# A change to a kernel

A Trainium2 kernel in Tile for eight cores. Each change is traced through the code before it is run; then its result is given, and at the end why.

## The reference

~~~python
import numpy as np
import jax
import jax.numpy as jnp
def _softmax(x, axis=-1):
    return jax.nn.softmax(x, axis=axis)
def _gelu(x):
    return jax.nn.gelu(x, approximate=True)
def _silu(x):
    return jax.nn.silu(x)
def _sigmoid(x):
    return jax.nn.sigmoid(x)
def _layernorm(x, axis=-1, eps=1e-5):
    m = jnp.mean(x, axis=axis, keepdims=True)
    v = jnp.var(x, axis=axis, keepdims=True)
    return (x - m) / jnp.sqrt(v + eps)
def _scatter_add(tgt, idx, src, axis=0):
    return tgt.at[idx].add(src)
def _segment_sum(src, seg, n):
    return jax.ops.segment_sum(src, seg, n)
kernel_name = 'mk_conv_preact_d1_conv_nchw256_8b64b0'
def setup_float32(seed: int = 0):
    np.random.seed(seed)
    _w = jnp.asarray
    def _rec_inputs():
        import jax
        import jax.numpy as jnp
        _gk = jax.random.key(0)
        x = 7.22e-05 + 1 * jax.random.normal(jax.random.fold_in(_gk, 1), (32, 256, 32, 32), jnp.float32)
        return x
    x = _rec_inputs()
    def _L0_conv_setup():
        import jax, jax.numpy as jnp
        import numpy as np
        N_HEADS = 8
        EMBED_C = 256
        OUT_C = 256
        MASK_CENTER = True
        def _to_multihead(t):
            B, C, S = t.shape
            return jnp.transpose(t.reshape(B, N_HEADS, C // N_HEADS, S), (0, 1, 3, 2))
        key = jax.random.key(0)
        ks = jax.random.split(key, 5)
        B, C, H, W = (32, 256, 32, 32)
        x = jax.random.normal(ks[0], (B, C, H, W), dtype=jnp.float32)
        s = 1.0 / np.sqrt(C)
        q_w = jax.random.normal(ks[1], (EMBED_C, C), dtype=jnp.float32) * s
        q_b = jax.random.normal(ks[2], (EMBED_C,), dtype=jnp.float32) * s
        kv_w = jax.random.normal(ks[3], (EMBED_C + OUT_C, C), dtype=jnp.float32) * s
        kv_b = jax.random.normal(ks[4], (EMBED_C + OUT_C,), dtype=jnp.float32) * s
        return {'x': x, 'q_w': q_w, 'q_b': q_b, 'kv_w': kv_w, 'kv_b': kv_b}
    _L0_conv_all = _L0_conv_setup()
    _L0_conv_in = {k: v for k, v in _L0_conv_all.items() if k in ('q_w', 'q_b', 'kv_w', 'kv_b', )}
    del _L0_conv_all
    return {
        "x": x,
        "L0_conv_q_w": _L0_conv_in["q_w"],
        "L0_conv_q_b": _L0_conv_in["q_b"],
        "L0_conv_kv_w": _L0_conv_in["kv_w"],
        "L0_conv_kv_b": _L0_conv_in["kv_b"],
    }
def reference_float32(x, L0_conv_q_w, L0_conv_q_b, L0_conv_kv_w, L0_conv_kv_b):
    import jax
    import jax.numpy as jnp
    def _L0_conv_ref(x, q_w, q_b, kv_w, kv_b):
        import jax, jax.numpy as jnp
        import numpy as np
        N_HEADS = 8
        EMBED_C = 256
        OUT_C = 256
        MASK_CENTER = True
        def _to_multihead(t):
            B, C, S = t.shape
            return jnp.transpose(t.reshape(B, N_HEADS, C // N_HEADS, S), (0, 1, 3, 2))
        B, C, H, W = x.shape
        S = H * W
        xf = x.reshape(B, C, S)
        q = jnp.einsum('oc,bcs->bos', q_w, xf) + q_b[None, :, None]
        kv = jnp.einsum('oc,bcs->bos', kv_w, xf) + kv_b[None, :, None]
        k, v = (kv[:, :EMBED_C], kv[:, EMBED_C:])
        q = _to_multihead(q)
        k = _to_multihead(k)
        v = _to_multihead(v)
        dk = k.shape[-1]
        mask = jnp.tril(jnp.ones((S, S), dtype=x.dtype), -int(MASK_CENTER))
        scores = jnp.einsum('bhqd,bhkd->bhqk', q, k) / jnp.sqrt(jnp.asarray(dk, x.dtype))
        scores = jnp.where(mask == 0, jnp.asarray(-10000.0, x.dtype), scores)
        attn = jax.nn.softmax(scores, axis=-1)
        attn = jnp.where(mask == 0, jnp.asarray(0.0, x.dtype), attn)
        out = jnp.einsum('bhqk,bhkd->bhqd', attn, v)
        out = jnp.transpose(out, (0, 1, 3, 2)).reshape(B, OUT_C, H, W)
        return out
    def _gn(v, G=32, eps=1e-5):
        B_, C_, H_, W_ = v.shape
        g = v.reshape(B_, G, C_ // G, H_, W_)
        m = jnp.mean(g, axis=(2, 3, 4), keepdims=True)
        s = jnp.var(g, axis=(2, 3, 4), keepdims=True)
        return ((g - m) / jnp.sqrt(s + eps)).reshape(v.shape)
    def _ln_c(v, eps=1e-6):
        m = jnp.mean(v, axis=1, keepdims=True)
        s = jnp.var(v, axis=1, keepdims=True)
        return (v - m) / jnp.sqrt(s + eps)
    def _ln_t(v, eps=1e-5):
        m = jnp.mean(v, axis=-1, keepdims=True)
        s = jnp.var(v, axis=-1, keepdims=True)
        return (v - m) / jnp.sqrt(s + eps)
    def _to_tokens(v):
        B_, C_, H_, W_ = v.shape
        return v.reshape(B_, C_, H_ * W_).transpose(0, 2, 1)
    def _from_tokens(t, like):
        B_, C_, H_, W_ = like.shape
        return t.transpose(0, 2, 1).reshape(B_, C_, H_, W_)
    x = x + _L0_conv_ref(_gn(x), L0_conv_q_w, L0_conv_q_b, L0_conv_kv_w, L0_conv_kv_b)
    return x
def setup_inputs():
    return {k: jnp.asarray(v).astype(jnp.bfloat16) for k, v in setup_float32(0).items()}
def reference(**inputs):
    out = reference_float32(**{k: v.astype(jnp.float32) for k, v in inputs.items()})
    return jax.tree.map(lambda v: v.astype(jnp.bfloat16), out)
~~~

## The kernel

This version passes the check below.

~~~python
import concourse.bass as bass
import concourse.tile as tile
from concourse import mybir
BF = mybir.dt.bfloat16
F32 = mybir.dt.float32
ALU = mybir.AluOpType
ACTF = mybir.ActivationFunctionType
def input_shard_spec():
    return {"x": (("core_a", "core_b", "hbm"), None, None, None)}
def kernel(tc, ins, outs):
    nc = tc.nc
    x = ins["x"]
    out = outs[0]
    NI = x.shape[0]
    S = 1024
    CH = 256
    NC = S // CH
    xv = x[:, :, :, :].rearrange("b (t p) h w -> b p t (h w)", p=128)
    ov = out[:, :, :, :].rearrange("(r b) (t p) h w -> b t p r (h w)", b=NI, p=128)
    scale = 1.0 / float(32.0) ** 0.5
    from contextlib import ExitStack
    with ExitStack() as es:
        cpool = es.enter_context(tc.sbuf_pool(name="const", bufs=1))
        rpool = es.enter_context(tc.sbuf_pool(name="recv", bufs=1))
        xpool = es.enter_context(tc.sbuf_pool(name="x", bufs=1))
        qkv = es.enter_context(tc.sbuf_pool(name="qkv", bufs=2))
        ppool = es.enter_context(tc.sbuf_pool(name="p", bufs=7))
        wk = es.enter_context(tc.sbuf_pool(name="wk", bufs=2))
        sps = es.enter_context(tc.psum_pool(name="sps", bufs=3))
        ops = es.enter_context(tc.psum_pool(name="ops", bufs=2))
        recv = [[rpool.tile([128, 8, S], BF, name=f"rv{b}_{t}") for t in range(2)] for b in range(NI)]
        cc = es.enter_context(
            tc.collective(
                replica_groups=[list(range(8))],
                shared_outs=[recv[b][t][:] for b in range(NI) for t in range(2)],
                sems=2 * NI - 1 + NC,
            )
        )
        xt = []
        for b in range(NI):
            xt.append(xpool.tile([128, 2, S], BF, name=f"x{b}"))
        nc.sync.dma_start(out=xt[0][:, 0, :], in_=xv[0][:, 0, :])
        nc.scalar.dma_start(out=xt[0][:, 1, :], in_=xv[0][:, 1, :])
        wq = ppool.tile([128, 2, 256], BF, name="wq", tag="pt")
        nc.sync.dma_start(out=wq[:], in_=ins["L0_conv_q_w"][:, :].rearrange("(t p) c -> p t c", p=128))
        wkv = ppool.tile([128, 4, 256], BF, name="wkv", tag="pt")
        nc.sync.dma_start(out=wkv[:], in_=ins["L0_conv_kv_w"][:, :].rearrange("(t p) c -> p t c", p=128))
        bqk = cpool.tile([128, 4], BF, name="bqk")
        nc.sync.dma_start(out=bqk[:, 0:2], in_=ins["L0_conv_q_b"][:].rearrange("(t p) -> p t", p=128))
        nc.sync.dma_start(out=bqk[:, 2:4], in_=ins["L0_conv_kv_b"][0:256].rearrange("(t p) -> p t", p=128))
        bv1 = cpool.tile([1, 256], BF, name="bv1")
        nc.sync.dma_start(out=bv1[:], in_=ins["L0_conv_kv_b"][256:512].rearrange("(o c) -> o c", o=1))
        for b in range(1, NI):
            nc.sync.dma_start(out=xt[b][:], in_=xv[b])
        E = mybir.EngineType
        es.enter_context(tc.manual_schedule(engines={E.PE, E.DVE, E.Activation, E.Pool}))
        ones = cpool.tile([128, 128], BF, name="ones")
        nc.vector.memset(ones[:], 1.0)
        wact = cpool.tile([128, 1], F32, name="wact")
        nc.scalar.activation(wact[:], ones[:, 0:1], ACTF.Exp)
        ident = cpool.tile([128, 128], BF, name="ident")
        nc.gpsimd.affine_select(out=ident[:], in_=ones[:, :128], pattern=[[-1, 128]], compare_op=ALU.is_equal,
                                fill=0.0, base=0, channel_multiplier=1)
        gmat = cpool.tile([128, 128], F32, name="gmat")
        nc.vector.memset(gmat[:], 0.125)
        nc.gpsimd.affine_select(out=gmat[:], in_=gmat[:], pattern=[[-8, 16], [0, 8]], compare_op=ALU.is_ge,
                                fill=0.0, base=0, channel_multiplier=1)
        nc.gpsimd.affine_select(out=gmat[:], in_=gmat[:], pattern=[[8, 16], [0, 8]], compare_op=ALU.is_ge,
                                fill=0.0, base=7, channel_multiplier=-1)
        neghalf = cpool.tile([128, 2], F32, name="neghalf")
        nc.vector.memset(neghalf[:], -0.5)
        wT = cpool.tile([128, 2, 768], BF, name="wT")
        for ct in range(2):
            tp = sps.tile([128, 768], BF, name="tp", tag="S")
            for o in range(6):
                src = wq[:, o, ct * 128 : ct * 128 + 128] if o < 2 else wkv[:, o - 2, ct * 128 : ct * 128 + 128]
                nc.tensor.transpose(tp[:, o * 128 : o * 128 + 128], src, ident[:])
            nc.scalar.copy(wT[:, ct, :], tp[:])
        bvb = cpool.tile([128, 256], BF, name="bvb")
        bp = sps.tile([128, 256], F32, name="bp", tag="S")
        nc.tensor.matmul(bp[:], lhsT=ones[0:1, 0:128], rhs=bv1[:], start=True, stop=True)
        nc.scalar.copy(bvb[:], bp[:])
        dones = cpool.tile([128, 32], BF, name="dones")
        dsel = cpool.tile([128, NC, 32], BF, name="dsel")
        rsel = cpool.tile([128, NC, 4, 32], BF, name="rsel")
        dinit = cpool.tile([128, CH], F32, name="dinit")
        nu = cpool.tile([128, 2], F32, name="nu")
        def late_consts():
            nc.vector.memset(dones[:], 1.0)
            nc.vector.memset(dinit[:], 1.0)
            rs = rsel[:].rearrange("p c h f -> p f c h")[:, 0]
            nc.vector.tensor_reduce(nu[:, 0:1], rs[:, 1:], op=ALU.add, axis=mybir.AxisListType.XY)
            nc.vector.tensor_reduce(nu[:, 1:2], rs, op=ALU.add, axis=mybir.AxisListType.XY)
            nc.vector.tensor_scalar(nu[:], nu[:], -1.0, 1.0, ALU.mult, ALU.add)
            nc.vector.tensor_scalar(dinit[:, 1:], dinit[:, 1:], nu[:, 1:2], None, ALU.mult)
            nc.vector.tensor_copy(dinit[:, 0:1], nu[:, 0:1])
        st_img = {}
        def norm_parts(b, xcuts=((0, 512), (512, 1024))):
            D = {"done": set()}
            st_img[b] = D
            def alloc():
                D["stats"] = wk.tile([128, 2, 2, 6], F32, name="stats")
                D["mv"] = wk.tile([128, 2, 2], F32, name="mv")
                D["q"] = [qkv.tile([128, S], BF, name=f"q{t}") for t in range(2)]
                D["k"] = [qkv.tile([128, S], BF, name=f"k{t}") for t in range(2)]
                D["v"] = qkv.tile([128, 8, 256], BF, name="v")
            def st(t, k):
                def f():
                    if t == 0 and k == 0:
                        alloc()
                    nc.vector.bn_stats(D["stats"][:, t, k, :], xt[b][:, t, k * 512 : k * 512 + 512])
                    if k == 1:
                        nc.vector.bn_aggr(D["mv"][:, t, :], D["stats"][:, t, :, :])
                return f
            def chain_a():
                mv = D["mv"]
                sq = wk.tile([128, 2], F32, name="sq")
                nc.vector.tensor_tensor(sq[:], mv[:, :, 0], mv[:, :, 0], ALU.mult)
                nc.vector.scalar_tensor_tensor(mv[:, :, 1], mv[:, :, 1], 1e-5, sq[:], ALU.add, ALU.add)
            def chain_b():
                mv = D["mv"]
                gp = aux()
                nc.tensor.matmul(gp[:, 0:4], lhsT=gmat[:], rhs=mv[:].rearrange("p a b -> p (a b)"), start=True, stop=True)
                gs = wk.tile([128, 2, 2], F32, name="gs")
                D["gs"] = gs
                nc.vector.tensor_copy(gs[:].rearrange("p a b -> p (a b)"), gp[:, 0:4])
                sq2 = wk.tile([128, 2], F32, name="sq2")
                nc.vector.tensor_tensor(sq2[:], gs[:, :, 0], gs[:, :, 0], ALU.mult)
                var = wk.tile([128, 2], F32, name="var")
                nc.vector.tensor_tensor(var[:], gs[:, :, 1], sq2[:], ALU.subtract)
                nc.vector.tensor_scalar(var[:], var[:], 1e-5, None, ALU.max)
                rstd = wk.tile([128, 2], F32, name="rstd")
                D["rstd"] = rstd
                nc.gpsimd.tensor_tensor(rstd[:], var[:], neghalf[:], ALU.pow)
            def xn(lo, hi):
                def f():
                    if lo == 0:
                        D["nmr"] = wk.tile([128, 2], F32, name="nmr")
                        nc.vector.scalar_tensor_tensor(D["nmr"][:], D["gs"][:, :, 0], -1.0, D["rstd"][:], ALU.mult, ALU.mult)
                        D["xn"] = qkv.tile([128, 2, S], BF, name="xn", bufs=1)
                    sl = slice(lo, hi)
                    for t in range(2):
                        nc.vector.tensor_scalar(D["xn"][:, t, sl], xt[b][:, t, sl], D["rstd"][:, t : t + 1],
                                                D["nmr"][:, t : t + 1], ALU.mult, ALU.add)
                return f
            return [st(0, 0), st(0, 1), st(1, 0), st(1, 1), chain_a, chain_b] + [xn(lo, hi) for lo, hi in xcuts]
        def aux():
            return ops.tile([128, 512], F32, name="aux", tag="od")
        def qk(b, which, t, lo, w=512, eng="v"):
            def f():
                D = st_img[b]
                D["done"].update(("qk"[which], t, i) for i in range(lo // 256, (lo + w) // 256))
                dst = D["q" if which == 0 else "k"][t]
                pp = aux()
                o = which * 256 + t * 128
                sl = slice(lo, lo + w)
                for ct in range(2):
                    nc.tensor.matmul(pp[:, :w], lhsT=wT[:, ct, o : o + 128], rhs=D["xn"][:, ct, sl],
                                     start=(ct == 0), stop=(ct == 1))
                bias = bqk[:, which * 2 + t : which * 2 + t + 1]
                if eng == "v":
                    nc.vector.tensor_scalar(dst[:, sl], pp[:, :w], bias, None, ALU.add)
                else:
                    nc.scalar.activation(dst[:, sl], pp[:, :w], ACTF.Identity, bias=bias)
            return f
        def vv(b, m):
            def f():
                D = st_img[b]
                D["done"].add(("v", m))
                pp = aux()
                for n in range(2):
                    kb = 2 * m + n
                    for ct in range(2):
                        nc.tensor.matmul(pp[:, n * 256 : n * 256 + 256], lhsT=D["xn"][:, ct, kb * 128 : kb * 128 + 128],
                                         rhs=wT[:, ct, 512:768], start=(ct == 0), stop=(ct == 1))
                nc.vector.tensor_tensor(D["v"][:, 2 * m : 2 * m + 2, :], pp[:].rearrange("p (a b) -> p a b", a=2),
                                        bvb[:].unsqueeze(1).broadcast_to([128, 2, 256]), ALU.add)
            return f
        zero = cpool.tile([128, 128], BF, name="zero")
        nc.vector.memset(zero[:], 0.0)
        def keep_warm():
            if cur.get("open"):
                od = cur["od"]
                nc.tensor.matmul(od[:, 0, :], lhsT=zero[:], rhs=wT[:, 0, 0:CH], start=False, stop=False,
                                 skip_group_check=True)
        def ensure(D, keys):
            while not all(k in D["done"] for k in keys):
                _, f, w = pq.pop(0)
                f()
                load[0] += w
        def emit_S(b, t, c, j):
            D = st_img[b]
            ensure(D, [("k", t, j), ("q", t, c)])
            Q, K = D["q"][t], D["k"][t]
            diag = j == c
            w = 384 if diag else 512
            pts = []
            for g in range(2):
                sp = sps.tile([128, 2, 512], F32, name="sp", tag="S")
                for i in range(2):
                    for u in range(2):
                        h = 2 * g + u
                        kb = 2 * j + i
                        r = slice(32 * h, 32 * h + 32)
                        lo, off = (256, 128) if diag and i == 1 else (i * 256, 0)
                        nc.tensor.matmul(sp[:, u, lo : lo + CH - off], lhsT=K[r, kb * 128 : kb * 128 + 128],
                                         rhs=Q[r, c * CH + off : c * CH + CH], start=True, stop=True)
                pt = ppool.tile([128, 2, 512], BF, name="pt")
                nc.scalar.activation(pt[:, :, :w], sp[:, :, :w], ACTF.Exp, scale=scale)
                if diag:
                    v = pt[:].rearrange("p u (i f) -> p u i f", i=2)[:, :, :, :128]
                    nc.gpsimd.affine_select(out=v, in_=v, pattern=[[0, 2], [0, 2], [1, 128]], compare_op=ALU.is_ge,
                                            fill=0.0, base=-1, channel_multiplier=-1)
                pts.append(pt)
            return pts
        cur = {}
        vq, pq, oq, fq, rq = [], [], [], [], []
        def emit_PV(slot, pts, now):
            b, t, c, j, first, last, direct = slot
            D = st_img[b]
            ensure(D, [("v", j)])
            V = D["v"]
            if first:
                cur["od"] = ops.tile([128, 2, CH], F32, name="od", tag="od")
            od = cur["od"]
            diag = j == c
            for kind in range(2):
                for i in range(2):
                    for h in range(4):
                        r = slice(32 * h, 32 * h + 32)
                        if kind == 0:
                            lhsT = V[:, 2 * j + i, 128 * t + 32 * h : 128 * t + 32 * h + 32]
                        else:
                            lhsT = dones[:] if direct else dsel[:, c, :]
                        lo, off = (256, 128) if diag and i == 1 else (i * 256, 0)
                        nc.tensor.matmul(od[r, kind, off:], lhsT=lhsT, rhs=pts[h // 2][:, h % 2, lo : lo + CH - off],
                                         start=(first and kind == 0 and i == 0), stop=(last and kind == 1 and i == 1),
                                         skip_group_check=True, tile_position=(0, 32 * h))
            cur["open"] = not last
            if not last:
                return
            if direct:
                cs = slice(c * CH, c * CH + CH)
                final = t == 1 and c == NC - 1
                G = {"od": od}
                if not final:
                    G["od"] = wk.tile([128, 2, CH], F32, name="odc", bufs=1)
                    nc.vector.tensor_copy(G["od"][:], od[:])
                def inv(n, w):
                    def f():
                        o = G["od"]
                        if n == 0:
                            G["rd"] = wk.tile([128, CH], F32, name="rd", tag="rec")
                            G["ot"] = wk.tile([128, CH], BF, name="otd", tag="dsb")
                            if c == 0:
                                nc.vector.tensor_scalar(o[:, 1, 0:1], o[:, 1, 0:1], 1.0, None, ALU.add)
                        nc.vector.reciprocal(G["rd"][:, n : n + w], o[:, 1, n : n + w])
                    return f
                def fin():
                    at = wk.tile([128, CH], BF, name="atd", tag="recb")
                    nc.vector.tensor_tensor(at[:], G["od"][:, 0, :], G["rd"][:], ALU.mult)
                    nc.vector.tensor_tensor(G["ot"][:], at[:], xt[b][:, t, cs], ALU.add)
                    sem = cc.sems[2 * b + t + c]
                    dst = recv[b][t][:, :, cs]
                    inc = cc.remote_dma_broadcast_einops(dst, G["ot"][:], remote_sem=sem, repeat="R p f -> S p R f")
                    cc.wait_inc(sem, inc, acquire=[dst])
                    nc.sync.dma_start(out=ov[b, t][:, :, cs], in_=dst)
                lag = 0 if final else 1
                fq.extend([(now, inv(0, 128), 1.0), (now + lag, inv(128, 128), 1.0), (now + lag, fin, 0.6)])
                return
            if c == 0:
                D["o", t] = wk.tile([128, NC, CH], BF, name="osb", bufs=3)
                D["d", t] = wk.tile([128, CH], F32, name="dsb")
            osb, dsb = D["o", t], D["d", t]
            nc.vector.tensor_copy(osb[:, c, :], od[:, 0, :])
            nc.vector.tensor_tensor(dsb[:], od[:, 1, :], dinit[:] if c == 0 else dsb[:], ALU.add)
            if c == NC - 1:
                G = {}
                def rcp(n):
                    def f():
                        if n == 0:
                            G["recb"] = wk.tile([128, CH], BF, name="recb")
                        sl = slice(n * 128, n * 128 + 128)
                        with nc.allow_low_precision("the reciprocal is rounded to bf16 for the broadcast matmul"):
                            nc.vector.reciprocal(G["recb"][:, sl], dsb[:, sl])
                        if n == 1:
                            rq.extend([(clock[0] + 1, rpb(0), 0.6), (clock[0] + 2, rpb(1), 0.6)])
                    return f
                def rpb(n):
                    def f():
                        rp = aux()
                        for i in range(2):
                            nc.tensor.matmul(rp[:, i * 256 : i * 256 + 256],
                                             lhsT=rsel[:, 2 * n + i].rearrange("p a b -> p (a b)"),
                                             rhs=G["recb"][:], start=True, stop=True)
                        o2 = osb[:, 2 * n : 2 * n + 2, :].rearrange("p c f -> p (c f)")
                        nc.vector.tensor_tensor(o2, o2, rp[:], ALU.mult)
                        sl = slice(n * 512, n * 512 + 512)
                        nc.gpsimd.tensor_tensor(o2, o2, xt[b][:, t, sl], ALU.add)
                        if n == 1:
                            oq.append((clock[0], send))
                    return f
                def send():
                    sem = cc.sems[2 * b + t]
                    inc = cc.remote_dma_broadcast_einops(recv[b][t][:], osb[:].rearrange("p c f -> p (c f)"), remote_sem=sem,
                                                         repeat="R p f -> S p R f")
                    cc.wait_inc(sem, inc, acquire=[recv[b][t][:]])
                    nc.sync.dma_start(out=ov[b, t], in_=recv[b][t][:])
                fq.extend([(now, rcp(0), 1.0), (now + 2, rcp(1), 1.0)])
        slots = []
        for b in range(NI):
            for t in range(2):
                direct = b == NI - 1 and t == 1
                for c in range(NC):
                    order = [c] + list(range(c))
                    for n, j in enumerate(order):
                        slots.append((b, t, c, j, n == 0, n == len(order) - 1, direct))
        parts = norm_parts(0, ((0, 256), (256, 512), (512, 1024)))
        for f in parts[:5]:
            f()
        parts[5]()
        for c in range(NC):
            nc.gpsimd.affine_select(out=rsel[:, c], in_=ones[:, :128].rearrange("p (a b) -> p a b", a=4),
                                    pattern=[[-32, 4], [0, 32]], compare_op=ALU.is_equal,
                                    fill=0.0, base=-c, channel_multiplier=1)
        nc.vector.memset(dsel[:], 0.0)
        for c in range(NC):
            nc.vector.memset(dsel[:, c, c : c + 1], 1.0)
        parts[6]()
        qk(0, 1, 0, 0, 256)()
        qk(0, 0, 0, 0, 256, "a")()
        parts[7]()
        extra = {0: [qk(0, 1, 0, 256, 256), qk(0, 0, 0, 256, 256), vv(0, 0)], 1: [parts[8], qk(0, 1, 0, 512)],
                 2: [qk(0, 0, 0, 512), vv(0, 1), late_consts], 3: [vv(0, 2)]}
        pq.append((4, vv(0, 3), 0.6))
        pq.extend([(5, qk(0, 1 - i % 2, 1, 512 * (i // 2)), 0.66) for i in range(4)])
        def plan(b, at):
            p = norm_parts(b)
            units = [qk(b, 1, 0, 0), qk(b, 0, 0, 0), vv(b, 0), qk(b, 1, 0, 512), qk(b, 0, 0, 512), vv(b, 1), vv(b, 2),
                     vv(b, 3), qk(b, 1, 1, 0), qk(b, 0, 1, 0), qk(b, 1, 1, 512), qk(b, 0, 1, 512)]
            def after_a():
                p[4]()
                pq.insert(0, (clock[0] + 2, after_b, 0.4))
            def after_b():
                p[5]()
                vq.insert(0, (clock[0] + 1, p[6], 0.5))
                vq.insert(1, (clock[0] + 1, last_xn, 0.5))
            def last_xn():
                p[7]()
                pq.extend([(clock[0] + 1, f, 0.65) for f in units])
            vq.extend([(at + i, f, 0.7) for i, f in enumerate(p[:4])])
            vq.append((at + 4, after_a, 0.2))
        LAG = 2
        pend = []
        load, clock = [0.0], [0]
        def take(q, n):
            for e in q:
                if e[0] <= n:
                    q.remove(e)
                    e[1]()
                    load[0] += e[2] if len(e) > 2 else 0.0
                    return True
            return False
        def pump_pe(n):
            clock[0] = n
            load[0] = max(0.0, load[0] - 1.8)
            for f in extra.get(n, []):
                f()
            if not (take(rq, n) or (load[0] < 1.5 and take(pq, n))):
                keep_warm()
        def pump_dve(n):
            while take(fq, n):
                pass
            while load[0] < 0.9 and take(vq, n):
                pass
            while take(oq, n):
                pass
        n = 0
        for slot in slots + [None] * LAG:
            if slot is not None:
                if n % 20 == (4 if n < 20 else 0) and n // 20 + 1 < NI:
                    plan(n // 20 + 1, n)
                b, t, c, j = slot[:4]
                pend.append((slot, emit_S(b, t, c, j)))
            pump_pe(n)
            if len(pend) > LAG or slot is None:
                sl = pend.pop(0)
                emit_PV(*sl, n)
                load[0] += 0.67 if sl[0][5] else 0.0
            pump_dve(n)
            n += 1
        while pq or vq or oq or fq or rq:
            pump_pe(n)
            pump_dve(n)
            n += 1
~~~

## The check

Each version is built for the chip and then run in the instruction-level simulator with its race detector on. The run must end, and the outputs must be finite and agree with the reference within bounds. A version can fail by a data race, a semaphore race, a deadlock, NaN or inf, wrong values, a read of memory that it has not written, or a refusal by the build. The simulator fills memory that was never written with NaN and refuses most reads of bytes that still belong to an earlier tile. Tile gives a tile its slot at its first write; tiles of one tag take their slots in the order in which the code first writes them, while other ready work may be reordered; a deadlock over slots is found when the kernel is built.

## Change 1, to the kernel above

~~~diff
--- before.py
+++ after.py
@@ -33,7 +33,7 @@
             tc.collective(
                 replica_groups=[list(range(8))],
                 shared_outs=[recv[b][t][:] for b in range(NI) for t in range(2)],
-                sems=2 * NI - 1 + NC,
+                sems=4 * NI + 1,
             )
         )
         xt = []
@@ -81,19 +81,16 @@
         nc.tensor.matmul(bp[:], lhsT=ones[0:1, 0:128], rhs=bv1[:], start=True, stop=True)
         nc.scalar.copy(bvb[:], bp[:])
         dones = cpool.tile([128, 32], BF, name="dones")
-        dsel = cpool.tile([128, NC, 32], BF, name="dsel")
-        rsel = cpool.tile([128, NC, 4, 32], BF, name="rsel")
-        dinit = cpool.tile([128, CH], F32, name="dinit")
-        nu = cpool.tile([128, 2], F32, name="nu")
+        dsel = cpool.tile([128, 2 * NC, 32], BF, name="dsel")
+        rsel = cpool.tile([128, 2 * NC, 4, 32], BF, name="rsel")
+        nu = cpool.tile([128, 3], F32, name="nu")
         def late_consts():
             nc.vector.memset(dones[:], 1.0)
-            nc.vector.memset(dinit[:], 1.0)
-            rs = rsel[:].rearrange("p c h f -> p f c h")[:, 0]
-            nc.vector.tensor_reduce(nu[:, 0:1], rs[:, 1:], op=ALU.add, axis=mybir.AxisListType.XY)
-            nc.vector.tensor_reduce(nu[:, 1:2], rs, op=ALU.add, axis=mybir.AxisListType.XY)
-            nc.vector.tensor_scalar(nu[:], nu[:], -1.0, 1.0, ALU.mult, ALU.add)
-            nc.vector.tensor_scalar(dinit[:, 1:], dinit[:, 1:], nu[:, 1:2], None, ALU.mult)
-            nc.vector.tensor_copy(dinit[:, 0:1], nu[:, 0:1])
+            rs = rsel[:].rearrange("p k h f -> p f k h")[:, 0]
+            for i in range(2):
+                nc.vector.tensor_reduce(nu[:, i : i + 1], rs[:, 4 * i : 4 * i + 4], op=ALU.add, axis=mybir.AxisListType.XY)
+            nc.vector.tensor_reduce(nu[:, 2:3], rs[:, 0:1], op=ALU.add, axis=mybir.AxisListType.XY)
+            nc.vector.tensor_scalar(nu[:, 0:2], nu[:, 0:2], -1.0, 1.0, ALU.mult, ALU.add)
         st_img = {}
         def norm_parts(b, xcuts=((0, 512), (512, 1024))):
             D = {"done": set()}
@@ -224,94 +221,94 @@
                 cur["od"] = ops.tile([128, 2, CH], F32, name="od", tag="od")
             od = cur["od"]
             diag = j == c
-            for kind in range(2):
-                for i in range(2):
+            for i in range(2):
+                lo, off = (256, 128) if diag and i == 1 else (i * 256, 0)
+                for h in range(4):
+                    r = slice(32 * h, 32 * h + 32)
+                    nc.tensor.matmul(od[r, 0, off:], lhsT=V[:, 2 * j + i, 128 * t + 32 * h : 128 * t + 32 * h + 32],
+                                     rhs=pts[h // 2][:, h % 2, lo : lo + CH - off], start=(first and i == 0), stop=False,
+                                     skip_group_check=True, tile_position=(0, 32 * h))
+            for i in range(2):
+                lo, off = (256, 128) if diag and i == 1 else (i * 256, 0)
+                for u in [0] if direct else range(off // 128, 2):
                     for h in range(4):
                         r = slice(32 * h, 32 * h + 32)
-                        if kind == 0:
-                            lhsT = V[:, 2 * j + i, 128 * t + 32 * h : 128 * t + 32 * h + 32]
+                        if direct:
+                            o, w, lhsT = od[r, 1, off:], CH - off, dones[:]
                         else:
-                            lhsT = dones[:] if direct else dsel[:, c, :]
-                        lo, off = (256, 128) if diag and i == 1 else (i * 256, 0)
-                        nc.tensor.matmul(od[r, kind, off:], lhsT=lhsT, rhs=pts[h // 2][:, h % 2, lo : lo + CH - off],
-                                         start=(first and kind == 0 and i == 0), stop=(last and kind == 1 and i == 1),
-                                         skip_group_check=True, tile_position=(0, 32 * h))
+                            o, w, lhsT = od[r, 1, 0:128], 128, dsel[:, 2 * c + u, :]
+                        p0 = lo if direct else lo + 128 * u - off
+                        nc.tensor.matmul(o, lhsT=lhsT, rhs=pts[h // 2][:, h % 2, p0 : p0 + w], start=False,
+                                         stop=(last and i == 1 and (direct or u == 1)), skip_group_check=True,
+                                         tile_position=(0, 32 * h))
             cur["open"] = not last
             if not last:
                 return
+            sem = cc.sems[sem_of[b, t, c]]
             if direct:
                 cs = slice(c * CH, c * CH + CH)
-                final = t == 1 and c == NC - 1
-                G = {"od": od}
-                if not final:
-                    G["od"] = wk.tile([128, 2, CH], F32, name="odc", bufs=1)
-                    nc.vector.tensor_copy(G["od"][:], od[:])
-                def inv(n, w):
-                    def f():
-                        o = G["od"]
-                        if n == 0:
-                            G["rd"] = wk.tile([128, CH], F32, name="rd", tag="rec")
-                            G["ot"] = wk.tile([128, CH], BF, name="otd", tag="dsb")
-                            if c == 0:
-                                nc.vector.tensor_scalar(o[:, 1, 0:1], o[:, 1, 0:1], 1.0, None, ALU.add)
-                        nc.vector.reciprocal(G["rd"][:, n : n + w], o[:, 1, n : n + w])
-                    return f
-                def fin():
-                    at = wk.tile([128, CH], BF, name="atd", tag="recb")
-                    nc.vector.tensor_tensor(at[:], G["od"][:, 0, :], G["rd"][:], ALU.mult)
-                    nc.vector.tensor_tensor(G["ot"][:], at[:], xt[b][:, t, cs], ALU.add)
-                    sem = cc.sems[2 * b + t + c]
-                    dst = recv[b][t][:, :, cs]
-                    inc = cc.remote_dma_broadcast_einops(dst, G["ot"][:], remote_sem=sem, repeat="R p f -> S p R f")
-                    cc.wait_inc(sem, inc, acquire=[dst])
-                    nc.sync.dma_start(out=ov[b, t][:, :, cs], in_=dst)
-                lag = 0 if final else 1
-                fq.extend([(now, inv(0, 128), 1.0), (now + lag, inv(128, 128), 1.0), (now + lag, fin, 0.6)])
+                rd = wk.tile([128, CH], F32, name="rd", bufs=1)
+                nc.vector.reciprocal(rd[:], od[:, 1, :])
+                at = wk.tile([128, CH], BF, name="atd", bufs=1)
+                nc.vector.tensor_tensor(at[:], od[:, 0, :], rd[:], ALU.mult)
+                nc.vector.tensor_tensor(at[:], at[:], xt[b][:, t, cs], ALU.add)
+                send(b, t, sem, cs, at[:])
                 return
-            if c == 0:
-                D["o", t] = wk.tile([128, NC, CH], BF, name="osb", bufs=3)
-                D["d", t] = wk.tile([128, CH], F32, name="dsb")
+            piece = piece_of(b, t, c)
+            n = len(piece)
+            c0 = piece[0]
+            if c == c0:
+                D["o", t] = wk.tile([128, 2, CH], BF, name="osb", bufs=5)
+                D["d", t] = wk.tile([128, 128], F32, name="dsb")
             osb, dsb = D["o", t], D["d", t]
-            nc.vector.tensor_copy(osb[:, c, :], od[:, 0, :])
-            nc.vector.tensor_tensor(dsb[:], od[:, 1, :], dinit[:] if c == 0 else dsb[:], ALU.add)
-            if c == NC - 1:
-                G = {}
-                def rcp(n):
-                    def f():
-                        if n == 0:
-                            G["recb"] = wk.tile([128, CH], BF, name="recb")
-                        sl = slice(n * 128, n * 128 + 128)
-                        with nc.allow_low_precision("the reciprocal is rounded to bf16 for the broadcast matmul"):
-                            nc.vector.reciprocal(G["recb"][:, sl], dsb[:, sl])
-                        if n == 1:
-                            rq.extend([(clock[0] + 1, rpb(0), 0.6), (clock[0] + 2, rpb(1), 0.6)])
-                    return f
-                def rpb(n):
-                    def f():
-                        rp = aux()
-                        for i in range(2):
-                            nc.tensor.matmul(rp[:, i * 256 : i * 256 + 256],
-                                             lhsT=rsel[:, 2 * n + i].rearrange("p a b -> p (a b)"),
-                                             rhs=G["recb"][:], start=True, stop=True)
-                        o2 = osb[:, 2 * n : 2 * n + 2, :].rearrange("p c f -> p (c f)")
-                        nc.vector.tensor_tensor(o2, o2, rp[:], ALU.mult)
-                        sl = slice(n * 512, n * 512 + 512)
-                        nc.gpsimd.tensor_tensor(o2, o2, xt[b][:, t, sl], ALU.add)
-                        if n == 1:
-                            oq.append((clock[0], send))
-                    return f
-                def send():
-                    sem = cc.sems[2 * b + t]
-                    inc = cc.remote_dma_broadcast_einops(recv[b][t][:], osb[:].rearrange("p c f -> p (c f)"), remote_sem=sem,
-                                                         repeat="R p f -> S p R f")
-                    cc.wait_inc(sem, inc, acquire=[recv[b][t][:]])
-                    nc.sync.dma_start(out=ov[b, t], in_=recv[b][t][:])
-                fq.extend([(now, rcp(0), 1.0), (now + 2, rcp(1), 1.0)])
+            nc.vector.tensor_copy(osb[:, c - c0, :], od[:, 0, :])
+            if c == c0:
+                nc.vector.tensor_scalar(dsb[:], od[:, 1, 0:128], nu[:, c0 // 2 : c0 // 2 + 1], None, ALU.add)
+                if c == 0:
+                    nc.vector.tensor_tensor(dsb[:, 0:1], dsb[:, 0:1], nu[:, 2:3], ALU.add)
+            else:
+                nc.vector.tensor_tensor(dsb[:], od[:, 1, 0:128], dsb[:], ALU.add)
+            if c != piece[-1]:
+                return
+            G = {}
+            def rcp():
+                G["recb"] = wk.tile([128, 128], BF, name="recb")
+                with nc.allow_low_precision("the reciprocal is rounded to bf16 for the broadcast matmul"):
+                    nc.vector.reciprocal(G["recb"][:], dsb[:])
+                rq.append((clock[0] + 1, rpb, 0.7))
+            def rpb():
+                w = n * CH
+                rp = aux()
+                for i in range(2 * n):
+                    nc.tensor.matmul(rp[:, i * 128 : i * 128 + 128],
+                                     lhsT=rsel[:, 2 * c0 + i].rearrange("p a b -> p (a b)"),
+                                     rhs=G["recb"][:], start=True, stop=True)
+                o2 = osb[:, :n, :].rearrange("p c f -> p (c f)")
+                sl = slice(c0 * CH, c0 * CH + w)
+                nc.vector.tensor_tensor(o2, o2, rp[:, :w], ALU.mult)
+                nc.gpsimd.tensor_tensor(o2, o2, xt[b][:, t, sl], ALU.add)
+                oq.append((clock[0], lambda: send(b, t, sem, sl, o2)))
+            fq.append((now, rcp, 1.0))
+        pieces = {(b, t): [[0, 1], [2, 3]] for b in range(NI) for t in range(2)}
+        pieces[NI - 1, 1] = [[0, 1], [2], [3]]
+        sem_of = {}
+        for (b, t), ps in pieces.items():
+            for p in ps:
+                k = len(set(sem_of.values()))
+                for c in p:
+                    sem_of[b, t, c] = k
+        def piece_of(b, t, c):
+            return next(p for p in pieces[b, t] if c in p)
+        def send(b, t, sem, sl, src):
+            dst = recv[b][t][:, :, sl]
+            inc = cc.remote_dma_broadcast_einops(dst, src, remote_sem=sem, repeat="R p f -> S p R f")
+            cc.wait_inc(sem, inc, acquire=[dst])
+            nc.sync.dma_start(out=ov[b, t][:, :, sl], in_=dst)
         slots = []
         for b in range(NI):
             for t in range(2):
-                direct = b == NI - 1 and t == 1
                 for c in range(NC):
+                    direct = b == NI - 1 and t == 1 and c == NC - 1
                     order = [c] + list(range(c))
                     for n, j in enumerate(order):
                         slots.append((b, t, c, j, n == 0, n == len(order) - 1, direct))
@@ -319,13 +316,13 @@
         for f in parts[:5]:
             f()
         parts[5]()
-        for c in range(NC):
-            nc.gpsimd.affine_select(out=rsel[:, c], in_=ones[:, :128].rearrange("p (a b) -> p a b", a=4),
+        for k in range(2 * NC):
+            nc.gpsimd.affine_select(out=rsel[:, k], in_=ones[:, :128].rearrange("p (a b) -> p a b", a=4),
                                     pattern=[[-32, 4], [0, 32]], compare_op=ALU.is_equal,
-                                    fill=0.0, base=-c, channel_multiplier=1)
+                                    fill=0.0, base=-k, channel_multiplier=1)
         nc.vector.memset(dsel[:], 0.0)
-        for c in range(NC):
-            nc.vector.memset(dsel[:, c, c : c + 1], 1.0)
+        for k in range(2 * NC):
+            nc.vector.memset(dsel[:, k, k : k + 1], 1.0)
         parts[6]()
         qk(0, 1, 0, 0, 256)()
         qk(0, 0, 0, 0, 256, "a")()
~~~

### Trace

1. The diff, hunk by hunk.
 - `sems=4 * NI + 1` replaces `2 * NI - 1 + NC`.
 - `dsel` and `rsel` grow to `2 * NC` selectors; `dinit` goes; `nu` becomes `[128, 3]`; `late_consts` computes `nu[:, 0:2]` from groups of four selectors.
 - `emit_PV`: the numerator loop is split from the denominator loop, whose non-direct form writes only `od[r, 1, 0:128]` (tag "od", one PSUM bank) with `dsel[:, 2 * c + u, :]`.
 - The direct tail writes `rd`, `atd` (bufs=1) at once. The other tail works per piece: `osb` `[128, 2, CH]` bufs=5, `dsb` `[128, 128]`, `rcp`, `rpb`, `send`.
 - `pieces`, `sem_of`, `piece_of` and `send` are new; `direct` narrows to `c == NC - 1` of the last image's second half.
 - The selector setup loops run over `2 * NC`.

2. Semaphore count. 32 images over 8 cores give NI = 4, so 17 semaphores. `pieces` holds 7 pairs of two pieces and one of three: 17. `k = len(set(sem_of.values()))` is taken once per piece before its chunks are entered, so k runs 0 to 16, with chunks of a piece sharing one. Does any semaphore carry two sends? `send` runs once per piece, at its last chunk, so each has one broadcast and one `wait_inc`. The index stays in range and no wait can be met by another piece's increment.

3. Names at call time. `sem_of`, `piece_of` and `send` are assigned after `emit_PV` is defined but before the slot loop calls it. `n`, `c0`, `sem`, `osb`, `dsb` are locals of one `emit_PV` call, so a later piece that rebinds `D["o", t]` does not disturb the pending `rpb` of the earlier one.

4. Accumulation bits in `od`. The tile is 2 × 256 × 4 = 2048 bytes, one bank. First slot, i = 0: each of four column tiles issues `start=(first and i == 0)` on columns 0 to 255 of its quadrant. The Trainium skill's PSUM page says such a matmul clears the bits of the whole bank in the quadrants it writes. Does the denominator then see stale data? Its first matmul, start=False on columns 256 to 383, finds clear bits and overwrites; u = 1 adds. No second start follows within the chunk, so the numerator survives. Columns 384 to 511 stay unwritten in the non-direct form, and only `od[:, 1, 0:128]` is read there. In the direct form i = 0 has off = 0 and writes all 256 columns that `reciprocal` reads.

5. Column arithmetic. Diagonal, i = 0: lo = 0, off = 0, u in (0, 1), p0 = 0 and 128. Diagonal, i = 1: lo = 256, off = 128, u = 1 only, p0 = 256 + 128 - 128 = 256, width 128, ending at 384, which is what the Exp wrote. Off-diagonal, i = 1: p0 = 256 and 384. All right. Selector column k = 2c + u holds ones, so row 32h + k receives the denominator of query block k for head h and the other rows receive exactly 0.

6. Constants before use. `late_consts` is in `extra[2]`, run by `pump_pe(2)`; the first `emit_PV` comes in the same trip after it, since pend exceeds LAG at n = 2. `nu` and `dones` are therefore written first. `rsel` and `dsel` are filled for all eight k before the slot loop.

7. Contents of `nu`. `affine_select` keeps a one where p - 32h - k = 0. So `rs[:, 4i:4i+4]` sums to 1 on rows with p mod 32 in 4i to 4i+3, and after `tensor_scalar(nu[:, 0:2], ..., -1.0, 1.0, ...)`, `nu[:, 0]` is 0 on rows 0 to 3 of each quadrant and 1 elsewhere; `nu[:, 1]` is 0 on rows 4 to 7 and 1 elsewhere. `nu[:, 2]` stays 1 on row 0 only, for the fully masked query 0, and is added to column 0 for c = 0.

8. Is every row of `dsb` nonzero before the reciprocal? Piece [0, 1]: c = 0 fills rows 0 and 1, rows 2 and 3 hold 0 + 0 until c = 1 adds block sums to them; other rows hold 1. Query 0 gets its 1. All nonzero. Piece [2, 3]: c = 2 fills rows 4 and 5, c = 3 fills 6 and 7. All nonzero.

9. The last image's t = 1 has `[[0, 1], [2], [3]]`. Piece [3] is c = 3, direct, and returns before `dsb`. Piece [2] is not direct: c0 = 2, n = 1. `nu[:, c0 // 2]` is `nu[:, 1]`, zero on rows 4 to 7. With c = 2 only k = 4 and 5 are selected, so rows 32h + 6 and 32h + 7 get 0 from PSUM plus 0 from `nu`. `c != piece[-1]` is false at once, so no later chunk adds to them. `dsb` is exactly 0 there in all 128 columns.

10. Does anything keep those rows out? `nc.vector.reciprocal(G["recb"][:], dsb[:])` covers all 128 partitions, giving 1/0 = inf on eight rows. `rpb` runs i = 0, 1 with `rsel[:, 4]` and `rsel[:, 5]` as lhsT over all 128 contraction rows. Those selectors are 0 on rows 6 and 7, but a matmul sums every product, and 0 × inf is NaN. Every element of `rp[:, 0:256]` becomes NaN, then `o2` by `ALU.mult`, then the sent chunk c = 2 of that half.

11. Remaining places. `rp` takes one bank for at most four 128-column matmuls, each overwriting its own columns. GpSimd touches only SBUF (`o2`, `xt`). SBUF: `osb` goes from 3 × 2 KiB to 5 × 1 KiB and `dinit` disappears, while the selectors grow by about 1.25 KiB; the shift is small. `atd` has one slot and one user. The aux and `od` rotation over two slots keeps one open accumulator and one short-lived tile, with `rpb` read out by DVE right after its matmuls.

12. Weighing: semaphores, bits, columns and space close. Step 10 holds on every schedule, because the zero rows follow from constants and the piece table alone. The forecast is a non-finite value, first as inf in `recb`, then NaN across chunk 2 of the last image's second channel half.

Verdict before the run: it produces NaN or inf (chance of passing: 4 in 100).

### Result

The version produced NaN or inf.

~~~text
concourse.bass_interp.WorkerFailure: Worker process crashed during simulation: 1 (exit code 1), 2 (exit code 1), 3 (exit code 1), 4 (exit code 1), 5 (exit code 1), 6 (exit code 1), 7 (exit code 1), 8 (exit code 1)
Worker 1 raised bass_rust.NonfiniteError: recb_3761 has 1024 nonfinite elements, 6.25%
(The other workers' errors are in this exception's `raised`, and on stderr.)
~~~

## Trying a fix

Steps 9 and 10 found it: `recb_3761` with 1024 nonfinite elements is eight rows of 128 columns, 6.25% of 128 × 128, the zero rows of piece `[2]`. A repair must supply a `nu` column holding ones there; this leaves the piece table intact.

~~~diff
--- before.py
+++ after.py
@@ -84,12 +84,11 @@
         dsel = cpool.tile([128, 2 * NC, 32], BF, name="dsel")
         rsel = cpool.tile([128, 2 * NC, 4, 32], BF, name="rsel")
-        nu = cpool.tile([128, 3], F32, name="nu")
+        nu = cpool.tile([128, 4], F32, name="nu")
         def late_consts():
             nc.vector.memset(dones[:], 1.0)
             rs = rsel[:].rearrange("p k h f -> p f k h")[:, 0]
-            for i in range(2):
-                nc.vector.tensor_reduce(nu[:, i : i + 1], rs[:, 4 * i : 4 * i + 4], op=ALU.add, axis=mybir.AxisListType.XY)
-            nc.vector.tensor_reduce(nu[:, 2:3], rs[:, 0:1], op=ALU.add, axis=mybir.AxisListType.XY)
-            nc.vector.tensor_scalar(nu[:, 0:2], nu[:, 0:2], -1.0, 1.0, ALU.mult, ALU.add)
+            for i, (lo, hi) in enumerate(((0, 4), (4, 8), (4, 6), (0, 1))):
+                nc.vector.tensor_reduce(nu[:, i : i + 1], rs[:, lo:hi], op=ALU.add, axis=mybir.AxisListType.XY)
+            nc.vector.tensor_scalar(nu[:, 0:3], nu[:, 0:3], -1.0, 1.0, ALU.mult, ALU.add)
         st_img = {}
         def norm_parts(b, xcuts=((0, 512), (512, 1024))):
@@ -264,7 +263,8 @@
             nc.vector.tensor_copy(osb[:, c - c0, :], od[:, 0, :])
             if c == c0:
-                nc.vector.tensor_scalar(dsb[:], od[:, 1, 0:128], nu[:, c0 // 2 : c0 // 2 + 1], None, ALU.add)
+                k = c0 // 2 + 2 - n
+                nc.vector.tensor_scalar(dsb[:], od[:, 1, 0:128], nu[:, k : k + 1], None, ALU.add)
                 if c == 0:
-                    nc.vector.tensor_tensor(dsb[:, 0:1], dsb[:, 0:1], nu[:, 2:3], ALU.add)
+                    nc.vector.tensor_tensor(dsb[:, 0:1], dsb[:, 0:1], nu[:, 3:4], ALU.add)
             else:
                 nc.vector.tensor_tensor(dsb[:], od[:, 1, 0:128], dsb[:], ALU.add)
~~~

Pieces `[0, 1]`, `[2, 3]` and `[2]` now pick columns 0, 1 and 2 of `nu`; column 2 is zero only on rows 4 and 5 of each quadrant, which c = 2 fills, so every row is nonzero. Column 3 keeps the one for query 0. `nu` grows by four bytes per partition. The remaining risk is a fault in the sends or the direct tail that the early stop hid; counts and slots close on paper. Chance of passing: 88 in 100.

The patched version passed the check.

The run passed, so the patch cures the fault in the simulator; it was not run on a chip. A new `nu` column is one repair and not, as the try says, one that must be made: setting those rows of `dsb` to one by other means would serve too. It adds no order beyond the reads of `nu` and gives up no part of the change: `[[0, 1], [2], [3]]` still sends chunk 2 by itself. The run also met the sends and the direct tail without a fault. The hunks were tested only together, and the printed code shows no other piece to mend.

## Why change 1 failed

The rule is that a reciprocal whose whole result is then contracted needs every element nonzero, so no row zeroed by the chosen `nu` column may be left unfilled by the piece's own selectors. A filled row must in turn be a zeroed one, or its denominator is one too large; query 0, which has no keys, gets its one on purpose. Before the change the four chunks together filled the four rows of each quadrant that `dinit` left at zero.

On a chip the fault would harm as well (not run): `rpb` contracts all the rows of its operand, so by ordinary float arithmetic zeros in `rsel` times inf give NaN in the sent chunk.

The trace in hindsight. The forecast was right, by the right cause: step 9 decided it and step 10 counted the rows that the message confirms. One step is false as worded: step 7, "`nu[:, 2]` stays 1 on row 0 only". `rs[:, 0:1]` sums k = 0 over four heads, so the ones sit on rows 0, 32, 64 and 96. This does not affect the finding. The NaN in `rp` was not observed, since the simulator stopped at the nonfinite `recb`. The patched version keeps the semaphores, selectors and column splits, and its pass bears out steps 2, 4 and 5 for the simulator only.

To carry over. When a grouping is split unevenly, recompute for each new group size the constant that fills the unselected rows: here the rows zeroed in `nu` must equal the rows that the piece's own `dsel` selectors fill, since a zeroed row left unfilled gives inf and a filled row not zeroed gives a wrong denominator.
